# Rescheduling of the quantised feed-forward chain, the mask preparation and the start-up work across the engines

A Trainium2 kernel in raw Bass, reviewed for correctness before it was run.

## The reference

~~~python
import numpy as np
import jax
import jax.numpy as jnp
def _softmax(x, axis=-1):
    return jax.nn.softmax(x, axis=axis)
def _gelu(x):
    return jax.nn.gelu(x, approximate=True)
def _silu(x):
    return jax.nn.silu(x)
def _sigmoid(x):
    return jax.nn.sigmoid(x)
def _layernorm(x, axis=-1, eps=1e-05):
    m = jnp.mean(x, axis=axis, keepdims=True)
    v = jnp.var(x, axis=axis, keepdims=True)
    return (x - m) / jnp.sqrt(v + eps)
def _scatter_add(tgt, idx, src, axis=0):
    return tgt.at[idx].add(src)
def _segment_sum(src, seg, n):
    return jax.ops.segment_sum(src, seg, n)
kernel_name = 'mk_flamingo_gated_d1_seqx_r4_7a1491'
def setup_inputs(seed: int=0):
    np.random.seed(seed)
    _w = jnp.asarray
    def _rec_inputs():
        import jax
        import jax.numpy as jnp
        _rk = jax.random.key(seed)
        x = 7.22e-05 + 1 * jax.random.normal(jax.random.fold_in(_rk, 1), (16, 112, 256), jnp.float32)
        _lenS = 112 - jax.random.randint(jax.random.fold_in(_rk, 7), (16,), 0, max(1, 112 // 4) + 1, jnp.int32)
        _lenS2 = 375 - jax.random.randint(jax.random.fold_in(_rk, 8), (16,), 0, max(1, 375 // 4) + 1, jnp.int32)
        _ctx_1024P = jax.random.normal(jax.random.fold_in(_rk, 11), (16, 16, 256), jnp.float32)
        _ctx_1024c = jax.random.dirichlet(jax.random.fold_in(_rk, 511), 0.3 * jnp.ones((16,), jnp.float32), (16, 375))
        _ctx_1024t = jnp.einsum('bsk,bkd->bsd', _ctx_1024c, _ctx_1024P)
        _ctx_1024t = _ctx_1024t * jax.lax.rsqrt(jnp.mean(jnp.square(_ctx_1024t)) + 1e-12) * 0.953939
        ctx_1024 = 4.13588e-05 + 0.999923 * (_ctx_1024t + 0.3 * jax.random.normal(jax.random.fold_in(_rk, 611), (16, 375, 256), jnp.float32))
        _validS = jnp.arange(112)[None, :] < _lenS[:, None]
        _validS2 = jnp.arange(375)[None, :] < _lenS2[:, None]
        _causal = jnp.tril(jnp.ones((112, 112), dtype=bool))
        mask_Bx1xSxS2_if1 = jnp.where(jnp.ones((16, 1, 112, 375), dtype=bool), 1, 0).astype(jnp.int32)
        _g = jax.random.normal(jax.random.fold_in(_rk, 9001), (2, 1), jnp.float32)
        _g = jnp.sign(_g) * jnp.maximum(jnp.abs(_g), 1.0) + (_g == 0) * 1.0
        g_xattn = _g[0]
        g_ffn = _g[1]
        return (x, ctx_1024, mask_Bx1xSxS2_if1, g_xattn, g_ffn)
    x, ctx_1024, mask_Bx1xSxS2_if1, g_xattn, g_ffn = _rec_inputs()
    def _L0_xattn_setup():
        import jax, jax.numpy as jnp
        import numpy as np
        B, S, D = (4, 512, 256)
        H = 16
        DK = D // H
        def _split_heads(x):
            b, s, _ = x.shape
            return x.reshape(b, s, H, DK).transpose(0, 2, 1, 3)
        key = jax.random.key(seed)
        ks = jax.random.split(key, 8)
        scale = 1.0 / np.sqrt(D)
        return {'q': jax.random.normal(ks[0], (B, S, D), dtype=jnp.float32), 'k': jax.random.normal(ks[1], (B, S, D), dtype=jnp.float32), 'v': jax.random.normal(ks[2], (B, S, D), dtype=jnp.float32), 'mask': jnp.ones((B, 1, S, S), dtype=jnp.int32), 'Wq': jax.random.normal(ks[3], (D, D), dtype=jnp.float32) * scale, 'bq': jnp.zeros((D,), dtype=jnp.float32), 'Wo': jax.random.normal(ks[4], (D, D), dtype=jnp.float32) * scale, 'bo': jnp.zeros((D,), dtype=jnp.float32)}
    _L0_xattn_all = _L0_xattn_setup()
    _L0_xattn_in = {k: v for k, v in _L0_xattn_all.items() if k in ('Wq', 'bq', 'Wo', 'bo')}
    del _L0_xattn_all
    def _L0_ffn_setup():
        import jax, jax.numpy as jnp
        import numpy as np
        INT8_MAX = 127.0
        def _absmax_scale(x, axes):
            amax = jnp.max(jnp.abs(x), axis=axes, keepdims=True)
            return jnp.maximum(amax, 1e-12) / INT8_MAX
        key = jax.random.key(seed)
        k1, k2 = jax.random.split(key)
        lhs = jax.random.normal(k1, (4, 2048, 256), dtype=jnp.float32)
        rhs = jax.random.normal(k2, (256, 256), dtype=jnp.float32)
        return {'lhs': lhs, 'rhs': rhs}
    _L0_ffn_all = _L0_ffn_setup()
    _L0_ffn_in = {k: v for k, v in _L0_ffn_all.items() if k in ('rhs',)}
    del _L0_ffn_all
    return {'x': x, 'ctx_1024': ctx_1024, 'mask_Bx1xSxS2_if1': mask_Bx1xSxS2_if1, 'g_xattn': g_xattn, 'g_ffn': g_ffn, 'L0_xattn_Wq': _L0_xattn_in['Wq'], 'L0_xattn_bq': _L0_xattn_in['bq'], 'L0_xattn_Wo': _L0_xattn_in['Wo'], 'L0_xattn_bo': _L0_xattn_in['bo'], 'L0_ffn_rhs': _L0_ffn_in['rhs']}
def reference(x, ctx_1024, mask_Bx1xSxS2_if1, g_xattn, g_ffn, L0_xattn_Wq, L0_xattn_bq, L0_xattn_Wo, L0_xattn_bo, L0_ffn_rhs):
    import jax
    import jax.numpy as jnp
    def _L0_xattn_ref(q, k, v, mask, Wq, bq, Wo, bo):
        import jax, jax.numpy as jnp
        import numpy as np
        B, S, D = (4, 512, 256)
        H = 16
        DK = D // H
        def _split_heads(x):
            b, s, _ = x.shape
            return x.reshape(b, s, H, DK).transpose(0, 2, 1, 3)
        qh = _split_heads(q @ Wq.T + bq)
        kh = _split_heads(k @ Wq.T + bq)
        vh = _split_heads(v @ Wq.T + bq)
        scores = jnp.einsum('bhqd,bhkd->bhqk', qh, kh) / jnp.sqrt(jnp.float32(DK))
        scores = jnp.where(mask == 0, jnp.float32(-1000000000.0), scores)
        p_attn = jax.nn.softmax(scores, axis=-1)
        x = jnp.einsum('bhqk,bhkd->bhqd', p_attn, vh)
        x = x.transpose(0, 2, 1, 3).reshape(q.shape[0], -1, H * DK)
        return x @ Wo.T + bo
    def _L0_ffn_ref(lhs, rhs):
        import jax, jax.numpy as jnp
        import numpy as np
        INT8_MAX = 127.0
        def _absmax_scale(x, axes):
            amax = jnp.max(jnp.abs(x), axis=axes, keepdims=True)
            return jnp.maximum(amax, 1e-12) / INT8_MAX
        lhs_scale = _absmax_scale(lhs, (2,))
        rhs_scale = _absmax_scale(rhs, (0,))
        q_lhs = jnp.clip(jnp.round(lhs / lhs_scale), -INT8_MAX, INT8_MAX).astype(jnp.int8)
        q_rhs = jnp.clip(jnp.round(rhs / rhs_scale), -INT8_MAX, INT8_MAX).astype(jnp.int8)
        acc = jax.lax.dot_general(q_lhs, q_rhs, (((2,), (0,)), ((), ())), preferred_element_type=jnp.int32)
        return acc.astype(jnp.float32) * lhs_scale * rhs_scale
    x = x + jnp.tanh(g_xattn[0]) * _L0_xattn_ref(_layernorm(x, axis=-1), ctx_1024, ctx_1024, mask_Bx1xSxS2_if1, L0_xattn_Wq, L0_xattn_bq, L0_xattn_Wo, L0_xattn_bo)
    x = x + jnp.tanh(g_ffn[0]) * _L0_ffn_ref(_layernorm(x, axis=-1), L0_ffn_rhs)
    return x
_drawn_inputs = setup_inputs
def setup_inputs(seed=0):
    import zlib
    import numpy as np
    out = dict(_drawn_inputs(seed))
    spreads = {'L0_xattn_bq': (0.0, 0.1), 'L0_xattn_bo': (0.0, 0.1)}
    factors = {}
    for name, (base, spread) in spreads.items():
        noise = np.random.default_rng([zlib.crc32(name.encode()), seed]).standard_normal(out[name].shape)
        drawn = base * np.exp(spread * noise) if base else spread * noise
        out[name] = jnp.asarray(drawn.astype(out[name].dtype))
    for name, factor in factors.items():
        out[name] = (out[name] * factor).astype(out[name].dtype)
    return out
~~~

## The kernel before

This version passed the check below.

Parts that the change does not touch are left out, as marked.

~~~python
from contextlib import ExitStack
import concourse.bass as bass
from concourse import mybir
F32 = mybir.dt.float32
BF16 = mybir.dt.bfloat16
I32 = mybir.dt.int32
ALU = mybir.AluOpType
ACT = mybir.ActivationFunctionType
AX_X = mybir.AxisListType.X
MASKED = -(2.0 ** 100)
ROUND = 1.5 * 2.0 ** 23
INT8_MAX = 127.0
LN_EPS = 1e-5
AMAX_FLOOR = 1e-12
LOWEST = -3.0e38
HI, MID, LO = 0, 1, 2
Q_PARTS = (HI, HI, HI, MID, MID, LO)
K_PARTS = (HI, MID, LO, HI, MID, HI)
def flamingo_gated_block(nc, x, ctx_t, mask, g_xattn, g_ffn, wq_t, bq, wo_t, bo, rhs_t, out):
    NB, S, D = x.shape
    KEYS = mask.shape[2]
    P = 128
    DC = D // P
    H = 16
    DK = D // H
    HH = H // 2
    KPAD = 384
    KC = KPAD // P
    CHUNK = [min(P, KEYS - c * P) for c in range(KC)]
    G = 4
    NG = H // G
    UNITS = NG * KC
    TERMS = DK * len(Q_PARTS)
    STACK = TERMS + 3
    VW = DK + 1
    NR, NT, NJ, NP_ = 3, 2, 2, 4
    MB = 4
    assert NB % MB == 0 and NB % 2 == 0
    with ExitStack() as stack_:
        def sb(name, shape, dt=F32):
            return stack_.enter_context(nc.sbuf_tensor(name, shape, dt))
        def bank(name):
            return stack_.enter_context(nc.psum_tensor(name, [P, 512], F32))
        def sem(name):
            return stack_.enter_context(nc.semaphore(name))
# ... lines 46 to 64 left out
        scale_row = sb("scale_row", [S, D])
        minus_half = sb("minus_half", [S, 1])
        minus_one = sb("minus_one", [S, 1])
        x_sb = sb("x_sb", [S, 2, 2, D])
        x_bo = sb("x_bo", [S, 6, D])
        ctx_sb = sb("ctx_sb", [P, 2, DC, KEYS])
        mask_sb = sb("mask_sb", [S, NB, KEYS], I32)
        penalty = sb("penalty", [S, NB, KPAD], BF16)
        masked_any = sb("masked_any", [S, NB])
        masked_row = sb("masked_row", [S, 1])
        masked_min = sb("masked_min", [1, 1])
# ... lines 76 to 89 left out
        k_stack = sb("k_stack", [P, 2, H, 2, KPAD], BF16)
        v_ones = sb("v_ones", [P, 4, KC, H, VW])
        masked_scores = sb("masked_scores", [S, NR, KEYS], BF16)
        row_max = sb("row_max", [S, 2, H])
# ... lines 94 to 104 left out
        mv2 = sb("mv2", [S, 2])
        var2 = sb("var2", [S, 1])
        rstd2 = sb("rstd2", [S, 1])
        centred = sb("centred", [S, D])
        amax = sb("amax", [S, 1])
# ... lines 110 to 126 left out
        s_ident = sem("ident_ready")
        s_const = sem("constants_ready")
        s_ones = sem("ones_rows_landed")
        s_bias = sem("scaled_bias_ready")
# ... lines 131 to 138 left out
        s_ctx = [sem(f"ctx_loaded{i}") for i in range(2)]
        s_mask = [sem(f"mask_loaded{i}") for i in range(NB // MB)]
        s_kst = [[sem(f"k_stack_landed{a}{i}") for i in range(2)] for a in range(DC)]
        s_qst = [[sem(f"q_stack_landed{a}{i}") for i in range(2)] for a in range(DC)]
# ... lines 143 to 147 left out
        s_stats1 = sem("stats1_ready")
        s_rstd1 = sem("rstd1_ready")
        s_y = sem("y_ready")
        s_xbo = sem("x_plus_bo_ready")
        s_pen = sem("penalty_ready")
        s_khi, s_krest, s_kmid, s_klo = (sem(f"k_{n}_ready") for n in ("hi", "rest", "mid", "lo"))
        s_qhi, s_qrest, s_qmid, s_qlo = (sem(f"q_{n}_ready") for n in ("hi", "rest", "mid", "lo"))
        s_rows = sem("row_scores_ready")
        s_max = sem("row_max_ready")
        s_mpart = sem("max_parts_ready")
        s_st = sem("scores_t_ready")
        s_p = sem("p_ready")
        s_pv = sem("pv_done")
        s_o = sem("o_t_copied")
        s_stats2 = sem("stats2_ready")
        s_amax = sem("amax_ready")
        s_toint = sem("to_int_ready")
        s_qround = sem("q_rounded")
        s_qint = sem("q_int_ready")
        s_ffn = sem("ffn_ready")
        s_final = sem("final_ready")
        s_dve = sem("vector_step")
        s_act = sem("scalar_step")
        s_pool = sem("gpsimd_step")
        JOBS = {
            0: [("k0", 4)], 1: [("xt", 4)], 2: [("m1", 0), ("q8", -2)], 3: [("ot", -1)], 4: [("qp", 4)],
            5: [("nt", -1), ("ff", -2)], 6: [("k1", 4)], 7: [], 8: [("m0", 1), ("wo", -1)],
            9: [("v0", 3)], 10: [("v1", 3)], 11: [("v2", 3)],
        }
        PERIODS = range(-5, NB + 2)
        MASK_PERIODS = (-3, -2, -2, -2)
        ROW_HEADS = (1, 2, 1, 2, 1, 1, 1, 2, 1, 2, 1, 1)
        KINDS = [k for u in range(UNITS) for k, _ in JOBS[u]]
        s_job = {k: sem(f"job_{k}_ready") for k in KINDS}
        s_read = {k: sem(f"job_{k}_read") for k in KINDS}
        order = [(k, t + lag) for t in PERIODS for u in range(UNITS) for k, lag in JOBS[u]
                 if 0 <= t + lag < NB]
        job_at = {job: i for i, job in enumerate(order)}
        def job_bank(kind, b):
            return job_ps[job_at[(kind, b)] % NJ]
        def has(b):
            return 0 <= b < NB
        def heads_in(u):
            return range(sum(ROW_HEADS[:u]), sum(ROW_HEADS[:u + 1]))
        def stacked(eng, landed, j, blocks):
            for a in range(DC):
# ... lines 194 to 196 left out
        def _(sp):
            def load_x(j):
                if j >= 2:
                    sp.wait_ge(s_y, 2 * (j - 1))
# ... lines 201 to 203 left out
            def load_ctx(b):
                if b >= 2:
                    sp.wait_ge(s_job["k1"], b - 1)
                sp.dma_start(ctx_sb[:, b % 2, :, :], ctx_t[b]).then_inc(s_ctx[b % 2], 16)
            def load_masks(i):
                sp.dma_start(mask_sb[:, MB * i:MB * (i + 1), :], mask[MB * i:MB * (i + 1)].rearrange("b s k -> s b k")
                             ).then_inc(s_mask[i], 16)
            def fill_stacks(j, a):
                for parts, src, dst, landed, ready in ((K_PARTS, k_part, k_stack, s_kst, (s_khi, s_kmid, s_klo)),
                                                       (Q_PARTS, q_part, q_stack, s_qst, (s_qhi, s_qmid, s_qlo))):
                    for part in (HI, MID, LO):
                        sp.wait_ge(ready[part], 2 * j + 2)
                        for i in [i for i, p in enumerate(parts) if p == part]:
                            sp.dma_start(
                                dst[DK * i:DK * (i + 1), j % 2, HH * a:HH * (a + 1), :, :
                                    ].rearrange("d h b n -> d (h b n)"),
                                src[:, j % 2, part, a, :, :].rearrange("p b n -> p (b n)")
                            ).then_inc(landed[a][j % 2], 16)
            def max_rows(b, a):
                sp.wait_ge(s_read[f"m{a}"], b + 1)
                if b >= 4:
                    sp.wait_ge(s_st, UNITS * (b - 3))
                sp.dma_start(q_stack[TERMS:STACK, b // 2 % 2, HH * a:HH * (a + 1), b % 2, :],
                             m_t[:, a, :]).then_inc(s_mrow[a][b % 2], 16)
            load_x(0)
            load_ctx(0)
            sp.dma_start(wq_sb[:], wq_t).then_inc(s_wq, 16)
            sp.dma_start(bq_sb[:], bq).then_inc(s_wq, 16)
            load_ctx(1)
            sp.dma_start(gates[:, 0:1], g_xattn.partition_broadcast(S)).then_inc(s_gates, 16)
            sp.dma_start(gates[:, 1:2], g_ffn.partition_broadcast(S)).then_inc(s_gates, 16)
            sp.dma_start(bo_row[:], bo.partition_broadcast(S)).then_inc(s_gates, 16)
            load_masks(0)
            for dst, src in ((wo_sb, wo_t), (rhs_sb, rhs_t)):
                sp.dma_start(dst[:], src).then_inc(s_weights, 16)
            load_x(1)
            for i in range(1, NB // MB):
                load_masks(i)
            for t in PERIODS:
                if t % 2 == 0 and 2 <= (t + 6) // 2 < NB // 2:
                    load_x((t + 6) // 2)
                if 2 <= t + 5 < NB:
                    load_ctx(t + 5)
                if t % 2 == 0 and has(t + 2):
                    j = (t + 2) // 2
                    if j == 0:
                        sp.wait_ge(s_const, 3)
                        for i in range(TERMS, STACK):
                            sp.dma_start(k_stack[i:i + 1, :, :, :, :].rearrange("p j h b n -> p (j h b n)"),
                                         ones_bf[:, :]).then_inc(s_ones, 16)
                    if j >= 2:
                        sp.wait_ge(s_st, 2 * UNITS * (j - 1))
                filling = t % 2 == 0 and has(t + 2)
# ... lines 257 to 264 left out
                b = t - 2
                if b == NB - 2:
                    sp.wait_ge(s_final, b + 1)
                    sp.dma_start(out[b], final[:, b // 2 % 2, 0, :]).then_inc(s_out[b // 2 % 2], 16)
                elif b == NB - 1:
                    sp.wait_ge(s_final, b + 1)
                    sp.dma_start(out[b], final[:, b // 2 % 2, 1, :]).then_inc(s_out[b // 2 % 2], 16)
                elif has(b) and b % 2 == 1:
                    sp.wait_ge(s_final, b + 1)
                    sp.dma_start(out[b - 1:b + 1].rearrange("b s d -> s b d"), final[:, b // 2 % 2, :, :]
                                 ).then_inc(s_out[b // 2 % 2], 16)
            stores = [16 * len(range(i, NB // 2, 2)) for i in range(2)]
            stores[(NB // 2 - 1) % 2] += 16
            for i in range(2):
                sp.wait_ge(s_out[i], stores[i])
        @block.tensor
        def _(pe):
# ... lines 282 to 300 left out
            def y_transpose(b):
                pe.wait_ge(s_y, b + 1)
                for c in range(DC):
                    ins = nc.tensor.transpose(job_bank("xt", b)[:, c * S:(c + 1) * S],
                                              y_sb[:, c * P:(c + 1) * P], ident[0:S, 0:S])
                return ins
            def q_projection(b):
                pe.wait_ge(s_read["xt"], b + 1)
                for a in range(DC):
                    for c in range(DC):
                        ins = mm(job_bank("qp", b)[:, a * S:(a + 1) * S], wq_sb[:, c, a * P:(a + 1) * P],
                                 y_t[:, c, :], c == 0, c == DC - 1)
                return ins
# ... lines 314 to 318 left out
            def o_transpose(b):
                pe.wait_ge(s_o, b + 1)
                for g in range(NG):
                    ins = nc.tensor.transpose(job_bank("ot", b)[0:S, g * P:(g + 1) * P],
                                              o_t[:, g * S:(g + 1) * S], ident[:, :])
                return ins
            def attn_transpose(b):
                pe.wait_ge(s_read["ot"], b + 1)
                for c in range(DC):
                    ins = nc.tensor.transpose(job_bank("nt", b)[:, c * S:(c + 1) * S],
# ... lines 329 to 335 left out
            def q_int_transpose(b):
                pe.wait_ge(s_qint, b + 1)
                for c in range(DC):
                    ins = nc.tensor.transpose(
                        job_bank("q8", b)[:, c * S // 2:(c + 1) * S // 2].bitcast(BF16),
                        q_int[:, c * P:(c + 1) * P], ident_bf[0:S, 0:S])
                return ins
            def ffn_product(b):
                pe.wait_ge(s_read["q8"], b + 1)
                for c in range(DC):
                    ins = mm(job_bank("ff", b)[0:S, 0:D], q_int_t[:, c, :], rhs_q[:, c, :], c == 0, c == DC - 1)
                return ins
            run = {
                "k0": lambda b: k_projection(b, 0), "k1": lambda b: k_projection(b, 1),
                "v0": lambda b: v_transpose(b, 0), "v1": lambda b: v_transpose(b, 1),
                "v2": lambda b: v_transpose(b, 2), "xt": y_transpose, "qp": q_projection,
                "m0": lambda b: max_transpose(b, 0), "m1": lambda b: max_transpose(b, 1),
                "ot": o_transpose, "nt": attn_transpose, "wo": out_projection,
                "q8": q_int_transpose, "ff": ffn_product,
            }
            def row_scores(b, h):
# ... lines 357 to 410 left out
            def period(t, masked):
                for u in range(UNITS):
                    n = UNITS * t + u
                    if has(t + 1):
                        for h in heads_in(u):
                            row_scores(t + 1, h)
                    if 0 <= n + 1 < UNITS * NB:
                        scores_t(n + 1, masked)
                    for kind, lag in JOBS[u]:
                        if has(t + lag):
                            bank_free(kind, t + lag)
                            run[kind](t + lag).then_inc(s_job[kind], 1)
                    if 0 <= n - 1 < UNITS * NB:
                        pv(n - 1)
            pe.wait_ge(s_wq, 32)
            pe.wait_ge(s_ident, 2)
            for t in PERIODS:
                if t == -1:
                    ffn_weight()
                    pe.wait_ge(s_ones, 48)
                    pe.wait_ge(s_const, 3)
                    any_masked = mask_flag()
                if -1 <= t < NB:
                    with pe.If(any_masked):
                        period(t, True)
# ... lines 436 to 440 left out
        def _(act):
# ... lines 442 to 460 left out
            def k_high(b):
                if b >= 4:
                    stacked(act, s_kst, b // 2 - 2, len(K_PARTS))
                act.wait_ge(s_read["k0"], b + 1)
                act.wait_ge(s_read["k1"], b + 1)
                nc.scalar.copy(k_part[:, b // 2 % 2, HI, :, b % 2, 0:KEYS], k32[:, b % 2, :, :]).then_inc(s_khi, 1)
            def v_copy(b, c):
# ... lines 468 to 471 left out
                nc.scalar.copy(
                    v_ones[0:n, b % 4, c, :, 0:DK].rearrange("k (a h) d -> k a h d", a=DC),
                    job_bank(f"v{c}", b)[0:n, 0:D].rearrange("k (a d h) -> k a h d", a=DC, d=DK),
                ).then_inc(s_read[f"v{c}"], 1)
            def y_copy(b):
                act.wait_ge(s_job["xt"], b + 1)
                if b >= 1:
                    act.wait_ge(s_job["qp"], b)
                nc.scalar.copy(y_t[:, :, :].rearrange("p c q -> p (c q)"),
                               job_bank("xt", b)[:, 0:DC * S]).then_inc(s_read["xt"], 1)
            def q_copy(b):
                act.wait_ge(s_job["qp"], b + 1)
                if b >= 1:
                    act.wait_ge(s_qrest, b)
                for a in range(DC):
                    ins = nc.scalar.activation(q32[:, a, :], job_bank("qp", b)[:, a * S:(a + 1) * S],
                                               ACT.Identity, bias=bq_scaled[:, a:a + 1], scale=DK ** -0.5)
                ins.then_inc(s_read["qp"], 1)
                act.wait_ge(s_read["qp"], b + 1)
                if b >= 4:
                    stacked(act, s_qst, b // 2 - 2, len(Q_PARTS))
# ... lines 493 to 499 left out
            def o_copy(b):
                act.wait_ge(s_pv, UNITS * (b + 1))
                if b >= 1:
                    act.wait_ge(s_job["ot"], b)
                nc.scalar.copy(o_t[:, :], o_ps[:, 0:NG * S]).then_inc(s_o, 1)
            def attn_copy(b):
# ... lines 506 to 508 left out
                nc.scalar.copy(attn_t[:, :, :].rearrange("p c q -> p (c q)"),
                               job_bank("nt", b)[:, 0:DC * S]).then_inc(s_read["nt"], 1)
            def q_int_make(b):
                act.wait_ge(s_qround, b + 1)
                if b >= 1:
                    act.wait_ge(s_job["q8"], b)
                nc.scalar.activation(q_int[:, :], q_round[:, :], ACT.Copy, bias=-ROUND).then_inc(s_qint, 1)
            def q_int_copy(b):
                act.wait_ge(s_job["q8"], b + 1)
                if b >= 1:
                    act.wait_ge(s_job["ff"], b)
                nc.scalar.copy(q_int_t[:, :, :].rearrange("p c q -> p (c q)"),
                               job_bank("q8", b)[:, 0:DC * S // 2].bitcast(BF16)).then_inc(s_read["q8"], 1)
            act.wait_ge(s_wq, 32)
            nc.scalar.mul(bq_scaled[:, :], bq_sb[:, :], DK ** -0.5).then_inc(s_bias, 1)
            act.wait_ge(s_bias, 1)
            act.wait_ge(s_gates, 16 * 3)
            nc.scalar.activation(tanh_g[:, :], gates[:, :], ACT.Tanh).then_inc(s_tanh, 1)
            act.wait_ge(s_tanh, 1)
            nc.scalar.activation(bo_row[:, :], bo_row[:, :], ACT.Copy, scale=tanh_g[:, 0:1]).then_inc(s_bo, 1)
            for t in PERIODS:
                for u in range(UNITS):
                    n = UNITS * t + u
                    if u == 1 and has(t - 1):
                        o_copy(t - 1)
                    if 0 <= n < UNITS * NB:
                        exp(n)
                    if u == 0 and has(t + 4):
                        k_copy(t + 4, 0)
                    if u == 1 and has(t + 4):
                        y_copy(t + 4)
                    if u == 1 and has(t - 2):
                        q_int_make(t - 2)
                    if u == 2 and has(t):
                        max_copy(t, 1)
                    if u == 2 and has(t - 2):
                        q_int_copy(t - 2)
                    if u == 4 and has(t + 4):
                        q_copy(t + 4)
                    if u == 5 and has(t - 1):
                        attn_copy(t - 1)
                    if u == 6 and has(t + 4):
                        k_copy(t + 4, 1)
                    if u == 7 and has(t + 4):
                        k_high(t + 4)
                    if u == 8 and has(t + 1):
                        max_copy(t + 1, 0)
                    if u >= 9 and has(t + 3):
                        if t + 3 == 0 and u == 9:
                            act.wait_ge(s_const, 3)
                        v_copy(t + 3, u - 9)
        @block.vector
        def _(dve):
# ... lines 562 to 566 left out
            def max_of_row(b, h):
                r = H * b + h
                dve.wait_ge(s_rows, r + 1)
                if h == 0:
                    dve.wait_ge(s_pen, b // MB + 1)
                    if b >= 2:
                        dve.wait_ge(s_mpart, 2 * (b - 1))
# ... lines 574 to 582 left out
            def q_mid(b):
# ... lines 584 to 586 left out
                nc.vector.tensor_copy(q_part[:, b // 2 % 2, MID, :, b % 2, :], q_rest[:, :, :]).then_inc(s_qmid, 1)
            def x_statistics(b):
                dve.wait_ge(s_x[b // 2 % 2], 16 * (b // 4 + 1))
                settle(nc.vector.bn_stats(stats1[:, :], x_sb[:, b // 2 % 2, b % 2, :]))
# ... lines 591 to 594 left out
            def normalise(b):
                dve.wait_ge(s_stats1, b + 1)
                dve.wait_ge(s_rstd1, b + 1)
                if b >= 1:
                    dve.wait_ge(s_job["xt"], b)
                nc.vector.tensor_scalar(y_sb[:, :], x_sb[:, b // 2 % 2, b % 2, :], mv1[:, 0:1], rstd1[:, 0:1],
                                        ALU.subtract, ALU.mult).then_inc(s_y, 1)
            def make_penalties(i):
                bs = slice(MB * i, MB * (i + 1))
                dve.wait_ge(s_mask[i], 16)
                nc.vector.tensor_scalar(penalty[:, bs, 0:KEYS], mask_sb[:, bs, :], 0.0, MASKED,
# ... lines 606 to 614 left out
            def divide_by_sum(b):
                dve.wait_ge(s_job["ot"], b + 1)
                o = job_bank("ot", b)[0:S, :].rearrange("q (h w) -> q h w", h=H)
                settle(nc.vector.reciprocal(inv_sum[:, :], o[:, :, DK]))
                if b >= 1:
                    dve.wait_ge(s_job["nt"], b)
                ins = nc.vector.tensor_tensor(attn[:, :].rearrange("q (h d) -> q h d", h=H), o[:, :, 0:DK],
                                              inv_sum[:, :].unsqueeze(2).to_broadcast([S, H, DK]), ALU.mult)
                ins.then_inc(s_read["ot"], 1)
                dve.wait_ge(s_read["ot"], b + 1)
            def gated_residual(b):
                dve.wait_ge(s_job["wo"], b + 1)
                dve.wait_ge(s_xbo, b + 1)
                if b >= 2:
                    dve.wait_ge(s_final, b - 1)
                nc.vector.scalar_tensor_tensor(out=x1[:, b % 2, :], in0=job_bank("wo", b)[0:S, 0:D],
                                               scalar=tanh_g[:, 0:1], in1=x_bo[:, b % 6, :],
                                               op0=ALU.mult, op1=ALU.add).then_inc(s_read["wo"], 1)
                dve.wait_ge(s_read["wo"], b + 1)
                settle(nc.vector.bn_stats(stats2[:, :], x1[:, b % 2, :]))
            def centre(b):
                if b >= 1:
                    dve.wait_ge(s_toint, b)
                nc.vector.bn_aggr(mv2[:, :], stats2[:, :]).then_inc(s_stats2, 1)
                dve.wait_ge(s_stats2, b + 1)
                settle(nc.vector.tensor_scalar(centred[:, :], x1[:, b % 2, :], mv2[:, 0:1], None, ALU.subtract))
                nc.vector.tensor_reduce(amax[:, :], centred[:, :], AX_X, ALU.max,
                                        apply_absolute_value=True).then_inc(s_amax, 1)
            def round_rows(b):
                dve.wait_ge(s_toint, b + 1)
                settle(nc.vector.tensor_scalar(q_low[:, :], centred[:, :], to_int[:, 0:1], INT8_MAX,
                                               ALU.mult, ALU.min))
                if b >= 1:
                    dve.wait_ge(s_qint, b)
                nc.vector.tensor_scalar(q_round[:, :], q_low[:, :], -INT8_MAX, ROUND,
                                        ALU.max, ALU.add).then_inc(s_qround, 1)
            def ffn_scale(b):
                dve.wait_ge(s_job["ff"], b + 1)
                dve.wait_ge(s_toint, b + 1)
                if b >= 1:
                    dve.wait_ge(s_final, b)
# ... lines 656 to 672 left out
                dve.wait_ge(s_ident, 2)
                for a in range(DC):
                    ins = nc.vector.tensor_scalar(scale_diag[:, a, :], ident[:, :], rhs_scale[:, a:a + 1], None,
                                                  ALU.mult)
                ins.then_inc(s_diag, 1)
            def ffn_weight_rows():
                dve.wait_ge(s_rhs_t, 1)
                nc.vector.tensor_copy(rhs_q[:, :, :].rearrange("p c n -> p (c n)"),
                                      rows_ps[0][:, 0:DC * D // 2].bitcast(BF16)).then_inc(s_setup, 1)
                dve.wait_ge(s_scale, 1)
                dve.wait_ge(s_tanh, 1)
                nc.vector.tensor_scalar(scale_row[:, :], rows_ps[1][0:S, 0:D], tanh_g[:, 1:2], None,
                                        ALU.mult).then_inc(s_setup, 1)
                dve.wait_ge(s_setup, 2)
            nc.vector.memset(o_ps[:, :], 0.0).then_inc(s_const, 1)
            nc.vector.memset(v_ones[:, :, :, :, :], 1.0).then_inc(s_const, 1)
            for t in PERIODS:
                if t == -2:
                    ffn_weight()
                if t == -1:
                    ffn_weight_rows()
                    mask_flag()
                for u in range(UNITS):
                    heads = list(heads_in(u)) if has(t + 1) else []
                    if u == 9 and has(t - 1):
                        gated_residual(t - 1)
                    if heads:
                        max_of_row(t + 1, heads[0])
                    for h in heads[1:]:
                        max_of_row(t + 1, h)
                    if u == 0 and has(t - 2):
                        round_rows(t - 2)
                    if u == 4 and has(t - 1):
                        divide_by_sum(t - 1)
                    if u == 6 and has(t + 4):
                        q_mid(t + 4)
                    if u == 6 and has(t - 2):
                        ffn_scale(t - 2)
                    if u == 7 and has(t + 5):
                        x_statistics(t + 5)
                    if u == 9 and has(t + 4):
                        k_mid(t + 4)
                    if u == 10 and has(t - 1):
                        centre(t - 1)
                    if u == 10 and t in MASK_PERIODS:
                        for i in range(NB // MB):
                            if MASK_PERIODS[i] == t:
                                make_penalties(i)
                    if u == 11 and has(t + 5):
                        normalise(t + 5)
        @block.gpsimd
        def _(pool):
            step = [0]
            def settle(ins):
                step[0] += 1
                ins.then_inc(s_pool, 1)
                pool.wait_ge(s_pool, step[0])
            def k_rest_of(b):
                pool.wait_ge(s_khi, b + 1)
                if b >= 1:
                    pool.wait_ge(s_kmid, b)
                    pool.wait_ge(s_klo, b)
                nc.gpsimd.tensor_tensor(k_rest[:, :, :], k32[:, b % 2, :, :], k_part[:, b // 2 % 2, HI, :, b % 2, 0:KEYS],
                                        ALU.subtract).then_inc(s_krest, 1)
            def k_low(b):
                pool.wait_ge(s_krest, b + 1)
                pool.wait_ge(s_kmid, b + 1)
                nc.gpsimd.tensor_tensor(k_part[:, b // 2 % 2, LO, :, b % 2, 0:KEYS], k_rest[:, :, :],
                                        k_part[:, b // 2 % 2, MID, :, b % 2, 0:KEYS], ALU.subtract).then_inc(s_klo, 1)
            def q_rest_of(b):
                pool.wait_ge(s_qhi, b + 1)
                if b >= 1:
                    pool.wait_ge(s_qmid, b)
                    pool.wait_ge(s_qlo, b)
                nc.gpsimd.tensor_tensor(q_rest[:, :, :], q32[:, :, :], q_part[:, b // 2 % 2, HI, :, b % 2, :],
                                        ALU.subtract).then_inc(s_qrest, 1)
            def q_low_of(b):
                pool.wait_ge(s_qrest, b + 1)
                pool.wait_ge(s_qmid, b + 1)
                nc.gpsimd.tensor_tensor(q_part[:, b // 2 % 2, LO, :, b % 2, :], q_rest[:, :, :], q_part[:, b // 2 % 2, MID, :, b % 2, :],
                                        ALU.subtract).then_inc(s_qlo, 1)
            def split_max(b, a):
                pool.wait_ge(s_max, H * b + HH * (a + 1))
                settle(nc.gpsimd.tensor_scalar(minus_max[:, :], row_max[:, b % 2, HH * a:HH * (a + 1)],
                                               -1.0, 1.0, ALU.mult, ALU.mult))
                if b >= 1:
                    pool.wait_ge(s_job[f"m{a}"], b)
                settle(nc.gpsimd.tensor_copy(m_part[:, a, HI, :], minus_max[:, :]))
                settle(nc.gpsimd.tensor_tensor(m_rest[:, :], minus_max[:, :], m_part[:, a, HI, :], ALU.subtract))
                settle(nc.gpsimd.tensor_copy(m_part[:, a, MID, :], m_rest[:, :]))
                nc.gpsimd.tensor_tensor(m_part[:, a, LO, :], m_rest[:, :], m_part[:, a, MID, :],
                                        ALU.subtract).then_inc(s_mpart, 1)
                pool.wait_ge(s_mpart, 2 * b + a + 1)
            def add_bo(b):
                pool.wait_ge(s_bo, 1)
                pool.wait_ge(s_x[b // 2 % 2], 16 * (b // 4 + 1))
                if b >= 6:
                    pool.wait_ge(s_read["wo"], b - 5)
                nc.gpsimd.tensor_tensor(x_bo[:, b % 6, :], x_sb[:, b // 2 % 2, b % 2, :], bo_row[:, :],
                                        ALU.add).then_inc(s_xbo, 1)
            def rstd_of_x(b):
                pool.wait_ge(s_stats1, b + 1)
                if b >= 1:
                    pool.wait_ge(s_y, b)
                settle(nc.gpsimd.tensor_scalar(var1[:, :], mv1[:, 1:2], LN_EPS, 1.0, ALU.add, ALU.mult))
                nc.gpsimd.tensor_tensor(rstd1[:, :], var1[:, :], minus_half[:, :], ALU.pow).then_inc(s_rstd1, 1)
            def quant_scale(b):
                pool.wait_ge(s_stats2, b + 1)
                settle(nc.gpsimd.tensor_scalar(var2[:, :], mv2[:, 1:2], LN_EPS, 1.0, ALU.add, ALU.mult))
                settle(nc.gpsimd.tensor_tensor(rstd2[:, :], var2[:, :], minus_half[:, :], ALU.pow))
                pool.wait_ge(s_amax, b + 1)
                settle(nc.gpsimd.tensor_scalar(amax_n[:, :], amax[:, :], rstd2[:, 0:1], AMAX_FLOOR,
                                               ALU.mult, ALU.max))
                if b >= 2:
                    pool.wait_ge(s_read["ff"], b - 1)
                settle(nc.gpsimd.tensor_scalar(row_scale[:, b % 2:b % 2 + 1], amax_n[:, :], 1.0 / INT8_MAX, 1.0,
                                               ALU.mult, ALU.mult))
                settle(nc.gpsimd.tensor_tensor(inv_scale[:, :], row_scale[:, b % 2:b % 2 + 1], minus_one[:, :],
                                               ALU.pow))
                if b >= 1:
                    pool.wait_ge(s_qround, b)
                nc.gpsimd.tensor_tensor(to_int[:, :], inv_scale[:, :], rstd2[:, :], ALU.mult).then_inc(s_toint, 1)
            def add_up(b):
                pool.wait_ge(s_read["ff"], b + 1)
                if b >= 4:
                    pool.wait_ge(s_out[b // 2 % 2], 16 * (b // 4))
                nc.gpsimd.tensor_tensor(final[:, b // 2 % 2, b % 2, :], ffn[:, :], x1[:, b % 2, :],
                                        ALU.add).then_inc(s_final, 1)
            settle(nc.gpsimd.memset(ones[:, :], 1.0))
            settle(nc.gpsimd.memset(ident[:, :], 0.0))
            nc.gpsimd.affine_select(out=ident[:, :], in_=ident[:, :], compare_op=ALU.not_equal, fill=1.0,
                                    base=0, pattern=[[-1, P]], channel_multiplier=1).then_inc(s_ident, 1)
            pool.wait_ge(s_ident, 1)
            nc.gpsimd.tensor_copy(ident_bf[:, :], ident[:, :]).then_inc(s_ident, 1)
            settle(nc.gpsimd.memset(minus_half[:, :], -0.5))
            settle(nc.gpsimd.memset(ones_bf[:, :], 1.0))
            settle(nc.gpsimd.memset(minus_one[:, :], -1.0))
            settle(nc.gpsimd.memset(k_part[:, :, :, :, :, KEYS:KPAD].rearrange("p j n a b k -> p (j n a b) k"), 0.0))
            pool.wait_ge(s_ident, 2)
            nc.gpsimd.memset(penalty[:, :, KEYS:KPAD], 0.0).then_inc(s_const, 1)
            for t in PERIODS:
                for u in range(UNITS):
                    if u == 0 and has(t):
                        split_max(t, 1)
                    if u == 1 and has(t + 4):
                        add_bo(t + 4)
                    if u == 5 and has(t + 4):
                        q_rest_of(t + 4)
                    if u == 6 and has(t + 1):
                        split_max(t + 1, 0)
                    if u == 7 and has(t + 4):
                        q_low_of(t + 4)
                    if u == 7 and has(t - 2):
                        add_up(t - 2)
                    if u == 8 and has(t + 4):
                        k_rest_of(t + 4)
                    if u == 8 and has(t + 5):
                        rstd_of_x(t + 5)
                    if u == 10 and has(t + 4):
                        k_low(t + 4)
                    if u == 11 and has(t - 1):
                        quant_scale(t - 1)
def kernel(x, ctx_1024, mask_Bx1xSxS2_if1, g_xattn, g_ffn, L0_xattn_Wq, L0_xattn_bq, L0_xattn_Wo, L0_xattn_bo,
           L0_ffn_rhs):
    import numpy as _np
    import concourse.bacc as _bacc
    from concourse import mybir as _mybir
    from concourse.bass_utils import run_bass_kernel_spmd as _run
    nb, s, d = x.shape
    keys = ctx_1024.shape[1]
    c, heads = d // 128, 16
    dk, hh = d // heads, heads // (d // 128)
    def rows_first(w):
        return w.reshape(c, 128, w.shape[1]).transpose(1, 0, 2)
    wq_t = _np.asarray(L0_xattn_Wq).reshape(c, hh, dk, d).transpose(3, 0, 2, 1).reshape(d, d)
    bq = _np.asarray(L0_xattn_bq).reshape(c, hh, dk).transpose(2, 1, 0).reshape(128, c)
    arrays = {
# ... lines 850 to 862 left out
    args = [nc.dram_tensor(k, v.shape, _mybir.dt.from_np(v.dtype), kind="ExternalInput").ap()
            for k, v in arrays.items()]
    out = nc.dram_tensor("out_dram", (nb, s, d), _mybir.dt.float32, kind="ExternalOutput").ap()
# ... lines 866 to 869 left out
~~~

## The change

The change moves work off the crowded units of each period. The reciprocal deviation of the second layernorm becomes its own GpSimd step, `rstd_of_x1`, with its own semaphore `s_rstd2`, so that `quant_scale` can run at the start of the next period. Rounding, the int cast and the `q8` transpose each slide one unit later to match. Masks are loaded earlier and the penalties are built in idle start-up units, x statistics run earlier in the period, and the `v_ones` memset covers only the ones column.

~~~diff
--- before.py
+++ after.py
@@ -159,8 +159,9 @@
         s_p = sem("p_ready")
         s_pv = sem("pv_done")
         s_o = sem("o_t_copied")
         s_stats2 = sem("stats2_ready")
+        s_rstd2 = sem("rstd2_ready")
         s_amax = sem("amax_ready")
         s_toint = sem("to_int_ready")
         s_qround = sem("q_rounded")
         s_qint = sem("q_int_ready")
@@ -169,14 +170,14 @@
         s_dve = sem("vector_step")
         s_act = sem("scalar_step")
         s_pool = sem("gpsimd_step")
         JOBS = {
-            0: [("k0", 4)], 1: [("xt", 4)], 2: [("m1", 0), ("q8", -2)], 3: [("ot", -1)], 4: [("qp", 4)],
+            0: [("k0", 4)], 1: [("xt", 4)], 2: [("m1", 0)], 3: [("q8", -2), ("ot", -1)], 4: [("qp", 4)],
             5: [("nt", -1), ("ff", -2)], 6: [("k1", 4)], 7: [], 8: [("m0", 1), ("wo", -1)],
             9: [("v0", 3)], 10: [("v1", 3)], 11: [("v2", 3)],
         }
         PERIODS = range(-5, NB + 2)
-        MASK_PERIODS = (-3, -2, -2, -2)
+        MASK_UNITS = ((-4, 0), (-4, 7), (-3, 0), (-3, 7))
         ROW_HEADS = (1, 2, 1, 2, 1, 1, 1, 2, 1, 2, 1, 1)
         KINDS = [k for u in range(UNITS) for k, _ in JOBS[u]]
         s_job = {k: sem(f"job_{k}_ready") for k in KINDS}
         s_read = {k: sem(f"job_{k}_read") for k in KINDS}
@@ -229,17 +230,16 @@
             load_ctx(0)
             sp.dma_start(wq_sb[:], wq_t).then_inc(s_wq, 16)
             sp.dma_start(bq_sb[:], bq).then_inc(s_wq, 16)
             load_ctx(1)
+            for i in range(NB // MB):
+                load_masks(i)
+            load_x(1)
             sp.dma_start(gates[:, 0:1], g_xattn.partition_broadcast(S)).then_inc(s_gates, 16)
             sp.dma_start(gates[:, 1:2], g_ffn.partition_broadcast(S)).then_inc(s_gates, 16)
             sp.dma_start(bo_row[:], bo.partition_broadcast(S)).then_inc(s_gates, 16)
-            load_masks(0)
             for dst, src in ((wo_sb, wo_t), (rhs_sb, rhs_t)):
                 sp.dma_start(dst[:], src).then_inc(s_weights, 16)
-            load_x(1)
-            for i in range(1, NB // MB):
-                load_masks(i)
             for t in PERIODS:
                 if t % 2 == 0 and 2 <= (t + 6) // 2 < NB // 2:
                     load_x((t + 6) // 2)
                 if 2 <= t + 5 < NB:
@@ -536,13 +536,13 @@
                     if u == 0 and has(t + 4):
                         k_copy(t + 4, 0)
                     if u == 1 and has(t + 4):
                         y_copy(t + 4)
-                    if u == 1 and has(t - 2):
-                        q_int_make(t - 2)
                     if u == 2 and has(t):
                         max_copy(t, 1)
                     if u == 2 and has(t - 2):
+                        q_int_make(t - 2)
+                    if u == 3 and has(t - 2):
                         q_int_copy(t - 2)
                     if u == 4 and has(t + 4):
                         q_copy(t + 4)
                     if u == 5 and has(t - 1):
@@ -633,11 +633,13 @@
                 dve.wait_ge(s_read["wo"], b + 1)
                 settle(nc.vector.bn_stats(stats2[:, :], x1[:, b % 2, :]))
             def centre(b):
                 if b >= 1:
-                    dve.wait_ge(s_toint, b)
+                    dve.wait_ge(s_rstd2, b)
                 nc.vector.bn_aggr(mv2[:, :], stats2[:, :]).then_inc(s_stats2, 1)
                 dve.wait_ge(s_stats2, b + 1)
+                if b >= 1:
+                    dve.wait_ge(s_qround, b)
                 settle(nc.vector.tensor_scalar(centred[:, :], x1[:, b % 2, :], mv2[:, 0:1], None, ALU.subtract))
                 nc.vector.tensor_reduce(amax[:, :], centred[:, :], AX_X, ALU.max,
                                         apply_absolute_value=True).then_inc(s_amax, 1)
             def round_rows(b):
@@ -684,9 +686,9 @@
                 nc.vector.tensor_scalar(scale_row[:, :], rows_ps[1][0:S, 0:D], tanh_g[:, 1:2], None,
                                         ALU.mult).then_inc(s_setup, 1)
                 dve.wait_ge(s_setup, 2)
             nc.vector.memset(o_ps[:, :], 0.0).then_inc(s_const, 1)
-            nc.vector.memset(v_ones[:, :, :, :, :], 1.0).then_inc(s_const, 1)
+            nc.vector.memset(v_ones[:, :, :, :, DK:VW], 1.0).then_inc(s_const, 1)
             for t in PERIODS:
                 if t == -2:
                     ffn_weight()
                 if t == -1:
@@ -699,26 +701,24 @@
                     if heads:
                         max_of_row(t + 1, heads[0])
                     for h in heads[1:]:
                         max_of_row(t + 1, h)
-                    if u == 0 and has(t - 2):
+                    if u == 1 and has(t - 2):
                         round_rows(t - 2)
                     if u == 4 and has(t - 1):
                         divide_by_sum(t - 1)
+                    if u == 5 and has(t + 5):
+                        x_statistics(t + 5)
                     if u == 6 and has(t + 4):
                         q_mid(t + 4)
+                    if (t, u) in MASK_UNITS:
+                        make_penalties(MASK_UNITS.index((t, u)))
                     if u == 6 and has(t - 2):
                         ffn_scale(t - 2)
-                    if u == 7 and has(t + 5):
-                        x_statistics(t + 5)
                     if u == 9 and has(t + 4):
                         k_mid(t + 4)
-                    if u == 10 and has(t - 1):
+                    if u == 9 and has(t - 1):
                         centre(t - 1)
-                    if u == 10 and t in MASK_PERIODS:
-                        for i in range(NB // MB):
-                            if MASK_PERIODS[i] == t:
-                                make_penalties(i)
                     if u == 11 and has(t + 5):
                         normalise(t + 5)
         @block.gpsimd
         def _(pool):
@@ -775,12 +775,16 @@
                 if b >= 1:
                     pool.wait_ge(s_y, b)
                 settle(nc.gpsimd.tensor_scalar(var1[:, :], mv1[:, 1:2], LN_EPS, 1.0, ALU.add, ALU.mult))
                 nc.gpsimd.tensor_tensor(rstd1[:, :], var1[:, :], minus_half[:, :], ALU.pow).then_inc(s_rstd1, 1)
-            def quant_scale(b):
+            def rstd_of_x1(b):
                 pool.wait_ge(s_stats2, b + 1)
                 settle(nc.gpsimd.tensor_scalar(var2[:, :], mv2[:, 1:2], LN_EPS, 1.0, ALU.add, ALU.mult))
-                settle(nc.gpsimd.tensor_tensor(rstd2[:, :], var2[:, :], minus_half[:, :], ALU.pow))
+                if b >= 1:
+                    pool.wait_ge(s_toint, b)
+                nc.gpsimd.tensor_tensor(rstd2[:, :], var2[:, :], minus_half[:, :], ALU.pow).then_inc(s_rstd2, 1)
+            def quant_scale(b):
+                pool.wait_ge(s_rstd2, b + 1)
                 pool.wait_ge(s_amax, b + 1)
                 settle(nc.gpsimd.tensor_scalar(amax_n[:, :], amax[:, :], rstd2[:, 0:1], AMAX_FLOOR,
                                                ALU.mult, ALU.max))
                 if b >= 2:
@@ -813,26 +817,28 @@
             for t in PERIODS:
                 for u in range(UNITS):
                     if u == 0 and has(t):
                         split_max(t, 1)
+                    if u == 0 and has(t - 2):
+                        quant_scale(t - 2)
                     if u == 1 and has(t + 4):
                         add_bo(t + 4)
                     if u == 5 and has(t + 4):
                         q_rest_of(t + 4)
+                    if u == 5 and has(t + 5):
+                        rstd_of_x(t + 5)
                     if u == 6 and has(t + 1):
                         split_max(t + 1, 0)
                     if u == 7 and has(t + 4):
                         q_low_of(t + 4)
                     if u == 7 and has(t - 2):
                         add_up(t - 2)
                     if u == 8 and has(t + 4):
                         k_rest_of(t + 4)
-                    if u == 8 and has(t + 5):
-                        rstd_of_x(t + 5)
+                    if u == 9 and has(t - 1):
+                        rstd_of_x1(t - 1)
                     if u == 10 and has(t + 4):
                         k_low(t + 4)
-                    if u == 11 and has(t - 1):
-                        quant_scale(t - 1)
 def kernel(x, ctx_1024, mask_Bx1xSxS2_if1, g_xattn, g_ffn, L0_xattn_Wq, L0_xattn_bq, L0_xattn_Wo, L0_xattn_bo,
            L0_ffn_rhs):
     import numpy as _np
     import concourse.bacc as _bacc
~~~

## The check

The check is the build for the chip, then a run in the instruction-level simulator with its race detector on. The run must end, and the outputs must be finite and agree with the reference within bounds. The ways it can end:

A. it passes
B. a data race: two accesses to the same memory (SBUF, PSUM or DRAM) that nothing orders, a PSUM bank conflict among them
C. a semaphore race: a wait that different increments can meet, or an increment or clear that is not ordered with a wait and can change what the wait sees
D. deadlock or hang: instructions wait on each other for ever, whether the build finds the cycle, the simulator stops, or the run times out
E. NaN or inf turns up in an output or on the way
F. wrong values: finite, but they differ from the reference by more than the check allows
G. a read of memory that was never written or still holds another tile's data, or an access out of bounds
H. the build refuses the kernel: no space, an operand or instruction that the hardware rules do not allow, or a check of the builder such as low-precision accumulation
I. the chip stops the program with an error

## The review, before the run

**Split of quant_scale: rstd2, var2, mv2.** `rstd_of_x1(b)` runs at period b+1, unit 9, and `quant_scale(b)` at period b+2, unit 0.
- `rstd2` is read by `quant_scale(b-1)`. Its next write waits `pool.wait_ge(s_toint, b)`, which the last reader increments.
- `var2` is rewritten only after `quant_scale(b-1)` has waited `s_rstd2 >= b`, so the previous `pow` is done.
- `mv2` is rewritten by `bn_aggr` after `dve.wait_ge(s_rstd2, b)`, which follows GpSimd's settled read. The Vector read in `centre(b-1)` was settled too.
- `s_rstd2` has one producer and one increment per batch.

**centred, amax, to_int, q_low.** `centre(b)` is at period b+1, unit 9; `round_rows(b-1)` is at period b+1, unit 1 on the same engine.
- `dve.wait_ge(s_qround, b)` covers the reuse of `centred` and is already reachable.
- `amax` is overwritten after `round_rows(b-1)` waited `s_toint >= b`, hence after `quant_scale(b-1)` read it.
- `to_int` keeps its `s_qround` wait. `q_low` is protected through `s_qround`, `s_toint`.
- `row_scale` has two columns and waits `s_read["ff"] >= b-1`.

**Job banks.** The linear order was m1, q8, ot and still is. Only the unit boundary moved, so `order`, `job_at` and the two-bank rotation are identical. q8 still reuses the bank of xt, and qp the bank of q8.

**Deadlock, period t.**
- GpSimd unit 0 needs only results from period t-1 or earlier, among them all row maxima of batch t, `s_amax` of t-2 and `s_qround` of t-3.
- Vector unit 1 runs its row maxima, then `round_rows(t-2)`. ScalarE unit 2 runs `exp`, `max_copy`, then `q_int_make`. TensorE unit 3 runs q8, then ot.
- With three row banks, TensorE unit 3 (heads 4 and 5) needs heads 1 and 2, whose maxima precede `round_rows`.
- `exp` of unit 3 needs `scores_t` issued in unit 2. qp in unit 4 needs `q_int_copy` of ScalarE unit 3, which needs q8 of unit 3.
- In unit 9, `k_mid` waits for GpSimd unit 8. `centre` then feeds `rstd_of_x1`, and `k_low` follows in unit 10. No edge points backwards.

**x statistics.** `x_statistics(t+5)` and `rstd_of_x(t+5)` both sit in unit 5. GpSimd takes `q_rest_of` first, and Vector reaches `q_mid` only in unit 6, so there is no circle. `load_x` for these rows is issued by the start of period t-1 and depends on `s_y` from period t-3. Each still comes after `normalise(t+4)` of the previous period, so `mv1` reuse is unchanged.

**Masks.** `MASK_UNITS` has four entries for NB // MB = 4, in rising order, and all finish before the first `s_pen` wait at t = -1. The moved loads have no waits. The penalty body and the 375..383 pad are disjoint bytes.

**Semaphores.** One more leaves the count far below 256, which is the Trainium skill's figure in its overview page.

**v_ones: the least trusted place.** The memset now writes only `DK:VW`. In chunk 2, `v_copy` fills n = 375 - 256 = 119 rows, so rows 119..127 of columns 0..15 are never written. If the hidden `pv` contracted over 128 rows, it would read memory that was never written.

The previous version argues against that. Those rows held 1.0 in every column including the ones column. The padded keys have score zero minus the row maximum, because the `k_part` pad is 0.0, `ones_bf` fills all KPAD columns and the penalty pad is 0.0. Nothing visible zeroes their probabilities. Contracting over them would have spoiled the softmax sum, yet that version passed, so `pv` must use `CHUNK[c]` rows. The ones column is ordered by `s_const` for both ScalarE and TensorE, and `v_copy` never overwrites it.

**Numerics.** The arithmetic is unchanged; only its timing moves.

Chances: A 89%, B 3%, C 1%, D 2%, E 1%, F 1%, G 2%, H 1%, I 0%.

Forecast: A

## The result

The version passed the check.

## Which parts matter

Each of these was run through the same check:

- the change without its part at lines 637 to 703 (from `dve.wait_ge(s_toint, b)`) of the kernel before: passed the check

## Why

The version passes because the order of steps inside each engine's queue, together with the semaphore waits, still orders the reuses followed below, and no moved step waits for something that comes after it in the schedule.

**The quantisation chain, followed for batch b.**
- `centre(b)` and `rstd_of_x1(b)` sit in period b+1, unit 9.
- `quant_scale(b)` is in period b+2, unit 0, and `round_rows(b)` in period b+2, unit 1.
- `q_int_make(b)` is in unit 2, and `q8` and `q_int_copy` are in unit 3 of that period.

On Vector, `round_rows(b-1)` (period b+1, unit 1) therefore always precedes `centre(b)` (period b+1, unit 9). It opens with `dve.wait_ge(s_toint, b + 1)`, which for batch b-1 is a wait for the value b. By then `quant_scale(b-1)` has finished reading `amax` and `rstd2`, and `rstd_of_x1(b-1)` has finished reading `mv2`. This protects `amax`, which gets no wait of its own in `centre`.

The same fact covers `rstd2`. `rstd_of_x1(b)` waits for `s_stats2`, and `centre(b)` raises that only after `round_rows(b-1)` has passed its wait. The added `pool.wait_ge(s_toint, b)` states the order a second time.

`centred` is read in `round_rows(b-1)` inside a `settle`, so that read is over before `centre(b)` starts. The added `dve.wait_ge(s_qround, b)` is a second guard too.

**What the run with a part left out shows.** Counted from the hunk headers, lines 637 to 703 cover three edits: the two waits in `centre`, the narrower `v_ones` memset, and the move of `round_rows` to unit 1. Putting the old text back there also passed. So `s_toint` in place of `s_rstd2`, no `s_qround` wait, and `round_rows` in unit 0, taken together, pass the check beside the other moves. The three edits were undone together, so no separate run exists for each.

**Job banks.** `order` is built period by period and unit by unit. The sequence m1, q8, ot is unchanged, so `job_at[(kind, b)] % NJ` gives every job its old bank.

**The `v_ones` memset.** Chunk 2 holds 375 - 256 = 119 keys. Rows 119 to 127 of columns 0 to 15 are now never written and hold NaN in the simulator. The pass, with finite outputs, shows that `pv` does not use them. `pe.wait_ge(s_const, 3)` orders the ones column before its readers.

**Masks.** `MASK_UNITS` lists four units in rising order, the last at period -3. Row maxima for batch 0 begin at period -1 in the same Vector queue, so the counts that `s_pen` is compared with keep their meaning.

**Small slips that would break it (not run).**
- Placing `round_rows` in unit 10 would put it after `centre` in the Vector queue. `centre(b)` would then wait for `s_qround` to reach b, which only the later `round_rows(b-1)` can raise, and Vector would hang.
- Writing the memset over `0:DK` would leave the ones column unwritten, and `pv` would read memory that was never written.

**Not settled.** No run drops only the waits in `rstd_of_x1`, or only the mask moves. No timing is shown, so nothing says whether the rescheduling is faster.

## On a chip

No chip run is shown, so the pass leaves open how the schedule behaves under real engine and DMA timing, and whether it gains anything. The new GpSimd hand-off of `rstd2` does carry a semaphore wait, `pool.wait_ge(s_rstd2, b + 1)`, which is the wait that the Trainium skill's GPSIMD Engine Reference asks for where a Pool instruction reads what another core wrote, since consecutive Pool instructions are no barrier between cores.

## The review in hindsight

The forecast was right. The deciding step for deadlock was walking period t engine by engine and finding that "No edge points backwards". The deciding step for memory was the `v_ones` argument: the earlier version held 1.0 in the padded rows of the ones column, so contracting over them would have spoiled the sums unless lines left out zeroed their probabilities, which pointed to `pv` stopping at the chunk's rows. The pass bears that out.

There is one point to add. The review named the explicit waits as what orders the reuse, which is sound: "`dve.wait_ge(s_qround, b)` covers the reuse of `centred`", and `s_toint` for `rstd2`. The first is redundant, since the read of `centred` in `round_rows` is inside a `settle` and earlier in the same queue. The run with that part left out passed without the wait. The `s_toint` wait on `rstd2` already follows from `s_stats2` through `round_rows`. The review used that chain for `amax` but did not say that the place of `round_rows` ahead of `centre` orders `rstd2`, `mv2` and `centred` as well.

## What to carry to other kernels

When steps of a software pipeline move between units, write down each step's period and unit for one batch, and check that each wait is met by a step that comes earlier in that schedule, and, where both steps share a unit, that the waits form no circle. Then ask what already orders each reused buffer: an earlier step on the same engine that waited for the reader may do it, and an added wait may be redundant. When a memset shrinks, count the rows and columns that no longer get any write, and find out whether any reader reaches them.
